# A change to a kernel

A Trainium2 kernel in raw Bass. Each change is traced through the code before it is run; then its result is given, and at the end why.

## The inputs

The reference program's inputs, by name, type and shape:

~~~text
x: float32 [6250, 128]
src: int32 [100000]
dst: int32 [100000]
edge_attr_16: float32 [100000, 16]
edge_attr_64: float32 [100000, 64]
edge_type_16: int32 [100000]
edge_weight: float32 [100000]
node_vec: float32 [6250]
L0_gnn_W_rel: float32 [3, 16, 128, 128]
L0_gnn_b_rel: float32 [3, 128]
L0_gnn_W_loop: float32 [3, 128, 128]
L0_gnn_W_gat: float32 [3, 128, 128]
L0_gnn_attn_l: float32 [3, 4, 32]
L0_gnn_attn_r: float32 [3, 4, 32]
L0_gnn_b_gat: float32 [3, 128]
L0_gnn_W_fuse: float32 [256, 128]
L0_gnn_b_fuse: float32 [128]
L0_gnn_W_gate: float32 [129, 128]
L0_gnn_b_gate: float32 [128]
L1_gnn_W1: float32 [128, 128]
L1_gnn_b1: float32 [128]
L1_gnn_g1: float32 [128]
L1_gnn_bt1: float32 [128]
L1_gnn_We1: float32 [256, 128]
L1_gnn_be1: float32 [128]
L1_gnn_We2: float32 [128, 1]
L1_gnn_be2: float32 [1]
L1_gnn_Wn1: float32 [128, 128]
L1_gnn_bn1: float32 [128]
L1_gnn_Wn2: float32 [128, 1]
L1_gnn_bn2: float32 [1]
L1_gnn_Wg: float32 [256, 128]
L1_gnn_bg: float32 [128]
L1_gnn_g2: float32 [128]
L1_gnn_bt2: float32 [128]
L2_gnn_W_lin: float32 [128, 128]
L2_gnn_W_edge: float32 [128, 16]
L2_gnn_att_src: float32 [1, 4, 32]
L2_gnn_att_dst: float32 [1, 4, 32]
L2_gnn_att_edge: float32 [1, 4, 32]
L2_gnn_bias: float32 [128]
L2_gnn_ln_gamma: float32 [128]
L2_gnn_ln_beta: float32 [128]
L3_gnn_Wt: float32 [1, 64]
L3_gnn_bt: float32 [64]
L3_gnn_Wq1: float32 [128, 128]
L3_gnn_bq1: float32 [128]
L3_gnn_Wk1: float32 [128, 128]
L3_gnn_bk1: float32 [128]
L3_gnn_Wv1: float32 [128, 128]
L3_gnn_bv1: float32 [128]
L3_gnn_We1: float32 [128, 128]
L3_gnn_Wskip1: float32 [128, 128]
L3_gnn_bskip1: float32 [128]
L3_gnn_Wq2: float32 [128, 128]
L3_gnn_bq2: float32 [128]
L3_gnn_Wk2: float32 [128, 128]
L3_gnn_bk2: float32 [128]
L3_gnn_Wv2: float32 [128, 128]
L3_gnn_bv2: float32 [128]
L3_gnn_We2: float32 [128, 128]
L3_gnn_Wskip2: float32 [128, 128]
L3_gnn_bskip2: float32 [128]
~~~

## The kernel

This version passes the check below. Parts that the changes do not touch are left out, as marked.

~~~python
from contextlib import ExitStack
import concourse.bass as bass
from concourse import mybir
F32 = mybir.dt.float32
BF16 = mybir.dt.bfloat16
I32 = mybir.dt.int32
U32 = mybir.dt.uint32
ALU = mybir.AluOpType
ACT = mybir.ActivationFunctionType
AX = mybir.AxisListType.X
P = 128
NODES, EDGES, D = 6250, 100000, 128
RELS, HEADS, DH = 16, 4, 32
NBINS = -(-NODES // P)
LAST = NODES - (NBINS - 1) * P
NB = 7
NSTEPS = NBINS // NB
EP = 125
EC = EDGES // EP
GT = 2
GE = GT * P
GPS = 4
ST = GPS * GT
NGROUPS = (EDGES + NBINS * (GE - 1)) // GE
NSUPER = -(-NGROUPS // GPS)
# ... lines 26 to 31 stand in the diff
ZW = HEADS * HZ
BIG = 1e30
LN_EPS = 1e-5
TWO_PI = 6.283185307179586
class Chain:
    def __init__(self, engine, sem, start=0):
        self.engine, self.sem, self.start, self.n = engine, sem, start, 0
    def link(self, ins):
        ins.then_inc(self.sem, 1)
        self.n += 1
        self.engine.wait_ge(self.sem, self.start + self.n)
    def end(self, per):
        assert self.n == per, self.n
def hold(engine, sem, value):
    if not isinstance(value, int) or value > 0:
        engine.wait_ge(sem, value)
def park(engine):
    engine.nop(nofuse=True)
# ... lines 50 to 63 left out
class Pass:
    def __init__(self, g, name):
        self.g, self.stack, self.name = g, ExitStack(), name
# ... lines 67 to 73 stand in the diff
                for used in self.used:
                    pool.sem_clear(used)
# ... lines 76 to 84 stand in the diff
        return self.used[-1]
def flip(pe, g, src, tile_ready, ready, flipped):
    pe.wait_ge(tile_ready, ready)
    for j in range(NB):
        ins = pe.transpose(g.bank[0][:, j * D:(j + 1) * D], src[:, j, :], g.ident[:, :])
    ins.then_inc(flipped, 1)
def keep_flipped(act, g, dst, flipped, value, kept):
    act.wait_ge(flipped, value)
    act.activation(flat(dst), g.bank[0][:, 0:NB * D], ACT.Copy).then_inc(kept, 1)
def product(pe, g, bank, pairs, made):
    for j in range(NB):
        for n, (tT, w) in enumerate(pairs):
            ins = pe.matmul(g.bank[bank][:, j * D:(j + 1) * D], tT[:, j, :], w,
                            start=n == 0, stop=n == len(pairs) - 1)
    ins.then_inc(made, 1)
# ... lines 100 to 146 left out
        dst_kept, rows_out, chain = p.semaphore("dst_kept"), p.semaphore("rows_out"), p.semaphore("chain")
# ... lines 148 to 282 left out
        made, gate_in, gate_made, chain = (p.semaphore("product_made"), p.semaphore("gate_in"), p.semaphore("gate_made"),
                                           p.semaphore("chain"))
# ... lines 285 to 318 left out
                def step(t):
                    hold(act, made, M * t)
                    keep_flipped(act, g, relT, flipped, F * t + 1, kept)
                    keep_flipped(act, g, gatT, flipped, F * t + 2, kept)
                    if gated:
                        act.wait_ge(made, M * t + 1)
                        keep_flipped(act, g, relT, flipped, F * t + 3, kept)
                        act.wait_ge(gate_in, t + 1)
                        act.activation(flat(gat), flat(rel), ACT.Sigmoid).then_inc(gate_made, 1)
                    if last:
                        deviation(act, stat, variance_ready, t + 1, deviation_ready)
# ... lines 330 to 373 left out
        made, bank_read, rows_ready, rows_out, chain = (p.semaphore("product_made"), p.semaphore("product_read"),
                                                        p.semaphore("rows_ready"), p.semaphore("rows_out"),
                                                        p.semaphore("chain"))
# ... lines 377 to 392 left out
                def step(t):
                    sp.wait_ge(rows_ready, t + 1)
                    park(sp)
                    sp.wait_ge(a_kept, t + 1)
                    park(sp)
                    sp.dma_start(tab[:, bins_of(t), :], row[:, :, :]).then_inc(rows_out, 16)
# ... lines 399 to 403 left out
                def step(t):
                    hold(pe, kept, 2 * t)
                    flip(pe, g, cur, tile_ready, t + 1, flipped)
                    pe.wait_ge(kept, 2 * t + 1)
                    hold(pe, bank_read, 2 * t)
                    product(pe, g, 1, [(curT, w1[:, :])], made)
                    flip(pe, g, hc, h_ready, t + 1, flipped)
                    pe.wait_ge(kept, 2 * t + 2)
                    hold(pe, a_kept, t)
                    product(pe, g, 2, [(curT, we1[:, 0, :])], made)
                    product(pe, g, 3, [(curT, we1[:, 1, :])], made)
# ... lines 415 to 417 left out
                def step(t):
                    hold(act, made, 3 * t)
                    keep_flipped(act, g, curT, flipped, 2 * t + 1, kept)
                    deviation(act, stat, variance_ready, t + 1, deviation_ready)
                    act.wait_ge(made, 3 * t + 1)
                    keep_flipped(act, g, curT, flipped, 2 * t + 2, kept)
                    act.wait_ge(made, 3 * t + 2)
                    hold(act, rows_out, 16 * t)
                    act.activation(row[:, :, D:2 * D], bank_tiles(g, 2), ACT.Copy).then_inc(a_kept, 1)
# ... lines 427 to 467 left out
        made, gate_in, gate_made, chain = (p.semaphore("product_made"), p.semaphore("gate_in"), p.semaphore("gate_made"),
                                           p.semaphore("chain"))
# ... lines 470 to 480 left out
                def step(t):
                    hold(pe, kept, 2 * t)
                    flip(pe, g, hc, tile_ready, 2 * t + 1, flipped)
                    pe.wait_ge(kept, 2 * t + 1)
                    flip(pe, g, ag, tile_ready, 2 * t + 2, flipped)
                    pe.wait_ge(kept, 2 * t + 2)
                    hold(pe, gate_in, t)
                    product(pe, g, 1, [(hT, wg[:, 0, :]), (aT, wg[:, 1, :])], made)
# ... lines 489 to 491 left out
                def step(t):
                    hold(act, made, t)
                    keep_flipped(act, g, hT, flipped, 2 * t + 1, kept)
                    keep_flipped(act, g, aT, flipped, 2 * t + 2, kept)
                    act.wait_ge(gate_in, t + 1)
                    act.activation(flat(gate), flat(gin), ACT.Sigmoid).then_inc(gate_made, 1)
                    deviation(act, stat, variance_ready, 2 * t + 1, deviation_ready)
                    deviation(act, stat, variance_ready, 2 * t + 2, deviation_ready)
# ... lines 500 to 527 left out
        bias, gamma, beta = (p.buffer(n, (P, D)) for n in ("bias", "gamma", "beta"))
        y, low, square, stat = p.buffer("y"), p.buffer("low"), p.buffer("square"), p.buffer("stat", (P, 4, NB))
        denom = p.buffer("denom", (P, NB, HEADS))
        loaded, low_ready, low_made, chain = (p.semaphore("weights_in"), p.semaphore("low_ready"), p.semaphore("low_made"),
                                              p.semaphore("chain"))
# ... lines 533 to 536 left out
                for tile, n in ((bias, "bias"), (gamma, "ln_gamma"), (beta, "ln_beta")):
# ... lines 538 to 541 left out
                def step(t):
                    deviation(act, stat, variance_ready, 2 * t + 1, deviation_ready)
                    act.wait_ge(low_ready, t + 1)
                    act.activation(flat(low), flat(low), ACT.Exp).then_inc(low_made, 1)
                    deviation(act, stat, variance_ready, 2 * t + 2, deviation_ready)
# ... lines 547 to 574 left out
        cur, curT, qs, row = p.buffer("cur"), p.buffer("curT"), p.buffer("qs"), p.buffer("row", (P, NB, D + ZW))
        loaded, tile_ready, flipped, kept = (p.semaphore("weights_in"), p.semaphore("tile_ready"), p.semaphore("flipped"),
                                             p.semaphore("kept"))
        made, taken, rows_ready, rows_out, chain = (p.semaphore("product_made"), p.semaphore("products_taken"),
                                                    p.semaphore("rows_ready"), p.semaphore("rows_out"), p.semaphore("chain"))
# ... lines 580 to 586 left out
                def step(t):
                    sp.wait_ge(rows_ready, t + 1)
                    park(sp)
                    sp.dma_start(tab[:, bins_of(t), :], row[:, :, :]).then_inc(rows_out, 16)
# ... lines 591 to 595 left out
                def step(t):
                    hold(pe, taken, t)
                    flip(pe, g, cur, tile_ready, t + 1, flipped)
                    pe.wait_ge(kept, t + 1)
                    for bank, n in ((1, "k"), (2, "v"), (3, "q"), (0, "skip")):
                        product(pe, g, bank, [(curT, w[n][:, :])], made)
# ... lines 602 to 604 left out
                def step(t):
                    hold(act, made, 4 * t)
                    keep_flipped(act, g, curT, flipped, t + 1, kept)
# ... lines 608 to 634 left out
def conv_close(g, last):
    nc = g.nc
    with Pass(g, f"close3{int(last)}") as p:
        y, square, stat = p.buffer("y"), p.buffer("square"), p.buffer("stat", (P, 4, NB))
        denom = p.buffer("denom", (P, NB, HEADS))
        chain, variance_ready, deviation_ready = (p.semaphore("chain"), p.semaphore("variance_ready"),
                                                  p.semaphore("deviation_ready"))
        written = p.semaphore("result_written")
        PER = ATTENDED_LINKS + (3 + NORM_LINKS if last else 1)
        with nc.Block() as block:
            if last:
# ... lines 646 to 649 left out
                def _(sp):
                    sp.wait_ge(chain, NSTEPS * PER)
                    full = (NBINS - 1) * P
                    sp.dma_start(g.out[0:full, :].rearrange("(b p) c -> p b c", p=P), g.x[:, 0:NBINS - 1, :]
                                 ).then_inc(written, 16)
                    sp.dma_start(g.out[full:NODES, :], g.x[0:LAST, NBINS - 1, :]).then_inc(written, 16)
                    sp.wait_ge(written, 32)
            @block.vector
            def _(v):
                def step(t):
# ... lines 660 to 666 left out
                        d.link(v.tensor_scalar(g.x[:, bins_of(t), :], y[:, :, :], 1.0, None, ALU.mult))
                    else:
# ... lines 669 to 684 stand in the diff
    return [engine.value_load(g.bin_row[0:1, bass.ds(u * GPS + k, 1)], min_val=0, max_val=NBINS - 1)
            for k in range(GPS)]
def make_onehot(v, g, u, onehot, onehot_made):
# ... lines 688 to 693 stand in the diff
    W = Z + ZW
# ... lines 695 to 710 stand in the diff
         sums_made, sums_taken, chain, cleared) = (p.semaphore(n) for n in (
             "ring_kept", "onehot_made", "onehot_flipped", "flipped_kept", "dst_spread", "parts_made",
             "parts_flipped", "parts_kept", "scores_spread", "group_scanned", "max_made", "max_spread", "arg_made",
             "weight_made", "rate_made", "rows_weighted", "sums_made", "sums_taken", "chain", "cleared"))
        if conv is not None:
            w_e = p.buffer("w_e", (P, D))
            feat = g.edge_score[:, :, :].rearrange("p t h -> p (t h)")[:, 0:2 * ST * P].rearrange(
# ... lines 718 to 756 stand in the diff
                    sp.dma_start(w_e[:, :], a[f"L3_gnn_We{conv}"]).then_inc(w_in, 16)
# ... lines 758 to 763 stand in the diff
                    load(0, 1)
                    with sp.Fori(1, NSUPER // 2) as q:
                        load(q, 0)
                        load(q, 1)
            @block.tensor
# ... lines 769 to 918 stand in the diff
                    for k in range(GPS):
                        now = g.top[:, bass.ds(bins[k], 1), :].rearrange("p b h -> p (b h)")
                        c.link(v.tensor_tensor(newmax[:, k, :], now, gmax[:, k, :], ALU.max))
                        c.link(v.tensor_tensor(fall[:, k, :], now, newmax[:, k, :], ALU.subtract))
                        ins = v.tensor_tensor(now, newmax[:, k, :], newmax[:, k, :], ALU.max)
                        if k < GPS - 1:
# ... lines 925 to 959 stand in the diff
    with Pass(g, "edges1") as p:
        rows, ring = p.buffer("rows", (P, 2, ST, W)), p.buffer("ring", (P, 2 * ST), U32)
        onehot = [p.buffer(f"onehot{s}", (P, ST, P)) for s in range(2)]
        flippedT = p.buffer("onehotT", (P, ST, P))
        we2, be2 = p.buffer("we2", (P, D)), p.buffer("be2", (P, 1))
        dot, gate = p.buffer("dot", (P, ST)), p.buffer("gate", (P, ST))
        wt, bt = p.buffer("wt", (P, 64)), p.buffer("bt", (P, 64))
        attrs, feat = p.buffer("attrs", (P, 2, ST * REC)), p.buffer("feat", (P, ST, P))
# ... lines 968 to 974 stand in the diff
         sums_made, sums_taken, chain, loaded, angle_made, cos_made, msg_copied, feat_flipped, featT_kept) = (
             p.semaphore(n) for n in (
# ... lines 977 to 979 left out
        flip_b, dst_b, feat_b, sum_b = g.bank[0], g.bank[1], g.bank[2], g.bank[3][:, 0:D]
        rec = g.rec.rearrange("(g p s) r -> p g (s r)", p=P, s=GT)
# ... lines 982 to 1005 stand in the diff
                load_row(sp, be2, a["L1_gnn_be2"], loaded)
                load_row(sp, wt, a["L3_gnn_Wt"].rearrange("o k -> (o k)"), loaded)
                load_row(sp, bt, a["L3_gnn_bt"], loaded)
                def load(q, s):
# ... lines 1010 to 1012 left out
                    sp.dma_start(attrs[:, s, :].rearrange("p (g r) -> p g r", g=GPS),
                                 rec[:, bass.ds(u * GPS, GPS), :]).then_inc(attrs_in[s], 16)
# ... lines 1015 to 1067 left out
            def _(act):
                act.wait_ge(loaded, 64)
                act.wait_ge(chain, 1)
                def one(q, s):
# ... lines 1072 to 1082 left out
                    act.activation(featT[:, s, :], feat_b[:, :], ACT.Copy).then_inc(featT_kept, 1)
                    act.wait_ge(dot_made, u + 1)
                    hold(act, rows_weighted, u)
                    act.activation(gate[:, :], dot[:, :], ACT.Sigmoid, bias=be2[:, 0:1]).then_inc(gate_made, 1)
# ... lines 1087 to 1092 left out
            def _(v):
# ... lines 1094 to 1097 left out
                def one(q, s):
                    u = q * 2 + s
# ... lines 1100 to 1106 stand in the diff
                    c.link(v.tensor_tensor(angle[:, :, :], rel[:, :].unsqueeze(2).to_broadcast(wide),
                                           wt[:, :].unsqueeze(1).to_broadcast(wide), ALU.mult))
# ... lines 1109 to 1148 left out
def program(nc, a, out):
    ctx = ExitStack()
    with ctx:
        def sb(name, shape, dt=F32):
            return ctx.enter_context(nc.sbuf_tensor(name, shape, dt))
# ... lines 1154 to 1156 left out
        def sem(name):
            counter[0] += 1
            return ctx.enter_context(nc.semaphore(f"{name}_{counter[0]}"))
        bank = [ctx.enter_context(nc.psum_tensor(f"bank{i}", [P, 1024], F32)) for i in range(4)]
# ... lines 1161 to 1163 left out
        table1 = dram("table1", [NBINS * P, 2 * D + 1])
# ... lines 1165 to 1168 left out
        identb = sb("identb", [P, P], BF16)
        ones = sb("ones", [P, P])
        before = sb("before", [P, P])
# ... lines 1172 to 1174 left out
        sel = sb("sel", [P, HEADS, P], BF16)
# ... lines 1176 to 1178 left out
        acc = sb("acc", [P, NBINS, D + ZW])
        top = sb("top", [P, NBINS, HEADS])
        dst = sb("dst", [P, NBINS, D])
        src_idx = sb("src_idx", [P, NTILES], U32)
# ... lines 1183 to 1412 left out
        with ExitStack() as ph:
# ... lines 1414 to 1427 left out
            with nc.Block() as block:
# ... lines 1429 to 1448 left out
                def _(v):
# ... lines 1450 to 1457 left out
                    def take(q, s):
                        k = q * 2 + s
                        r = buf[:, s, :].rearrange("p (t r) -> p t r", r=REC)
                        at = bass.ds(k * CT, CT)
# ... lines 1462 to 1471 left out
                        v.tensor_reduce(edge_score[:, at, :], prod[:, :, :, :], AX, ALU.add).then_inc(taken, 1)
# ... lines 1473 to 1478 left out
        g.nc, g.a, g.out, g.sem, g.bank, g.rec, g.edge_feat = nc, a, out, sem, bank, rec, edge_feat
        g.table0, g.table1, g.table2, g.table3 = table0, table1, table2, table3
# ... lines 1481 to 1488 stand in the diff
                              a["L0_gnn_attn_r"][layer].rearrange("h c -> (h c)"), layer)
            attention_edges(g, f"edges0{layer}", table0, rel_idx)
# ... lines 1491 to 1527 left out
~~~

## The check

Each version is built for the chip and then run in the instruction-level simulator with its race detector on. The run must end, and the outputs must be finite and agree with the reference within bounds. A version can fail by a data race, a semaphore race, a deadlock, NaN or inf, wrong values, a read of memory that it has not written, or a refusal by the build. The simulator fills memory that was never written with NaN and refuses most reads of bytes that still belong to an earlier tile.

## Change 1, to the kernel above

~~~diff
--- before.py
+++ after.py
@@ -26,6 +26,7 @@
 NGROUPS = NSUPER * GPS
 NTILES = NGROUPS * GT
 SLOTS = NTILES * P
+RING = 4
 REC = 64 + 16 + 4
 PLACE = 82 - 1
 HZ = DH + 1
@@ -67,7 +68,9 @@
         self.used = []
     def __enter__(self):
         return self
-    def __exit__(self, *_):
+    def __exit__(self, failed, *_):
+        if failed:
+            return
         with self.g.nc.Block() as block:
             @block.gpsimd
             def _(pool):
@@ -76,9 +79,10 @@
         self.stack.close()
     def buffer(self, name, shape=(P, NB, D), dt=F32):
         return self.stack.enter_context(self.g.nc.sbuf_tensor(f"{self.name}_{name}", list(shape), dt))
-    def gathers_before(self):
-        before = self.g.edge_passes * 16 * ST * NSUPER // 2
-        self.g.edge_passes += 1
+    def gathers_before(self, slots=RING):
+        before = list(self.g.seen)
+        for u in range(NSUPER):
+            self.g.seen[u % slots] += 16 * ST
         return before
     def semaphore(self, name):
         self.used.append(self.stack.enter_context(self.g.nc.semaphore(f"{self.name}_{name}")))
@@ -669,16 +673,22 @@
                         d.link(v.tensor_tensor(g.h[:, bins_of(t), :], y[:, :, :], skip, ALU.add))
                     d.end(PER)
                 steps(v, NSTEPS, step)
-def superblocks(engine, part_a, part_b):
-    part_a(0, 0)
-    part_a(0, 1)
-    part_b(0, 0)
-    with engine.Fori(0, (NSUPER - 2) // 2) as q:
-        part_a(q + 1, 0)
-        part_b(q, 1)
-        part_a(q + 1, 1)
-        part_b(q + 1, 0)
-    part_b((NSUPER - 2) // 2, 1)
+def superblocks(engine, step):
+    def full(q, s):
+        n, m = s + 2, s + 1
+        step((q + n // RING, n % RING), (q + m // RING, m % RING), (q, s))
+    step((0, 0), None, None)
+    step((0, 1), (0, 0), None)
+    for s in range(RING):
+        full(0, s)
+    with engine.Fori(1, (NSUPER - 2) // RING) as q:
+        for s in range(RING):
+            full(q, s)
+    end = (NSUPER - 2) // RING
+    step(None, (end, 1), (end, 0))
+    step(None, None, (end, 1))
+def number(qs):
+    return qs[0] * RING + qs[1]
 def tiles_of(u):
     return bass.ds(u * ST, ST)
 def load_bins(engine, g, u):
@@ -688,6 +698,26 @@
     v.tensor_tensor(onehot[:, :, :], g.place1[:, :].unsqueeze(1).to_broadcast([P, ST, P]),
                     g.places[:, tiles_of(u)].unsqueeze(2).to_broadcast([P, ST, P]), ALU.is_equal
                     ).then_inc(onehot_made, 1)
+def gather_rows(pool, g, table, index, ring, rows, ring_kept, sums_made, gathered):
+    def one(q, s):
+        u = q * len(rows) + s
+        hold(pool, sums_made, GPS * (u - len(rows) + 1))
+        hold(pool, ring_kept, u)
+        park(pool)
+        pool.tensor_copy(ring[:, s * ST:(s + 1) * ST], index[:, tiles_of(u)]).then_inc(ring_kept, 1)
+        pool.wait_ge(ring_kept, u + 1)
+        park(pool)
+        for j in range(ST):
+            pool.indirect_dma_start(out=rows[s][:, j, :], out_offset=None, in_=table,
+                                    in_offset=bass.IndirectOffsetOnAxis(ap=ring[:, s * ST + j:s * ST + j + 1], axis=0)
+                                    ).then_inc(gathered[s], 16)
+    for s in range(len(rows)):
+        one(0, s)
+    with pool.Fori(1, NSUPER // len(rows)) as q:
+        for s in range(len(rows)):
+            one(q, s)
+    for s in range(NSUPER % len(rows)):
+        one(NSUPER // len(rows), s)
 def attention_edges(g, name, table, index, scored_edges=False, conv=None):
     a, nc = g.a, g.nc
     Z = 0 if scored_edges else D
@@ -695,16 +725,20 @@
     A0 = 0 if conv is None and not scored_edges else Z
     ACC0 = D - Z + A0
     with Pass(g, name) as p:
-        rows, ring = p.buffer("rows", (P, 2, ST, W)), p.buffer("ring", (P, 2 * ST), U32)
-        onehot = [p.buffer(f"onehot{s}", (P, ST, P)) for s in range(2)]
+        spare = g.h[:, :, :].rearrange("p b c -> p (b c)")
+        rows = [spare[:, s * ST * W:(s + 1) * ST * W].rearrange("p (t c) -> p t c", c=W) for s in range(RING - 1)]
+        rows.append(p.buffer("rows3", (P, ST, W))[:, :, :])
+        ring = p.buffer("ring", (P, RING * ST), U32)
+        onehot = [p.buffer(f"onehot{s}", (P, ST, P)) for s in range(RING)]
         flippedT = [p.buffer(f"onehotT{s}", (P, ST, P)) for s in range(2)]
         maskT = [p.buffer(f"maskT{s}", (P, ST, P), BF16) for s in range(2)]
-        parts = [p.buffer(f"parts{s}", (P, ST, P), BF16) for s in range(2)]
+        parts = p.buffer("parts", (P, ST, P), BF16)
         partsT = [p.buffer(f"partsT{s}", (P, ST, P), BF16) for s in range(2)]
         score = [p.buffer(f"score{s}", (P, ST, HEADS)) for s in range(2)]
         rest = p.buffer("rest", (P, ST, HEADS))
         arg, weight = p.buffer("arg", (P, ST, HEADS)), p.buffer("weight", (P, ST, HEADS))
-        gmax, newmax, fall, rate = (p.buffer(n, (P, GPS, HEADS)) for n in ("gmax", "newmax", "fall", "rate"))
+        gmax, newmax, fall = (p.buffer(n, (P, GPS, HEADS)) for n in ("gmax", "newmax", "fall"))
+        rate = [p.buffer(f"rate{s}", (P, GPS, HEADS)) for s in range(2)]
         gathered, seen = g.gathered, p.gathers_before()
         (ring_kept, onehot_made, onehot_flipped, flipped_kept, dst_spread, parts_made, parts_flipped, parts_kept,
          scores_spread, group_scanned, max_made, max_spread, arg_made, weight_made, rate_made, rows_weighted,
@@ -718,39 +752,20 @@
                 "p (s c) -> p s c", s=2)
             feat_in = [p.semaphore(f"feat_in{s}") for s in range(2)]
             w_in, half_ready, half_taken = p.semaphore("w_in"), p.semaphore("half_ready"), p.semaphore("half_taken")
-            feat_used = p.semaphore("feat_used")
         flip_b = g.bank[0]
         partsT_b = flip_b[:, 0:512].bitcast(BF16)
         spread_b = [g.bank[1], g.bank[2]]
-        small_b = g.bank[3][:, 0:512]
+        small_b = g.bank[3][:, 0:2 * ST * HEADS]
         sum_b = g.bank[3][:, 512:512 + W - A0]
         dst_b, max_b = small_b[:, 0:ST * HEADS], small_b[:, ST * HEADS:2 * ST * HEADS]
         def hview(t):
             return t.rearrange("p (b h) -> p b h", h=HEADS)
         def zrows(s):
-            return rows[:, s, :, Z:Z + ZW].rearrange("p b (h z) -> p b h z", h=HEADS)
+            return rows[s][:, :, Z:Z + ZW].rearrange("p b (h z) -> p b h z", h=HEADS)
         with nc.Block() as block:
             @block.gpsimd
             def _(pool):
-                rows_used = sums_made
-                def one(q, s):
-                    u = q * 2 + s
-                    hold(pool, rows_used, GPS * (u - 1))
-                    hold(pool, ring_kept, u)
-                    park(pool)
-                    pool.tensor_copy(ring[:, s * ST:(s + 1) * ST], index[:, tiles_of(u)]).then_inc(ring_kept, 1)
-                    pool.wait_ge(ring_kept, u + 1)
-                    park(pool)
-                    for j in range(ST):
-                        pool.indirect_dma_start(
-                            out=rows[:, s, j, :], out_offset=None, in_=table,
-                            in_offset=bass.IndirectOffsetOnAxis(ap=ring[:, s * ST + j:s * ST + j + 1], axis=0)
-                            ).then_inc(gathered[s], 16)
-                one(0, 0)
-                one(0, 1)
-                with pool.Fori(1, NSUPER // 2) as q:
-                    one(q, 0)
-                    one(q, 1)
+                gather_rows(pool, g, table, index, ring, rows, ring_kept, sums_made, gathered)
             if conv is not None:
                 @block.sync
                 def _(sp):
@@ -758,6 +773,7 @@
                     def load(q, s):
                         u = q * 2 + s
                         hold(sp, half_ready, 2 * (u - 1))
+                        park(sp)
                         sp.dma_start(feat[:, s, :], g.edge_feat[:, bass.ds(u * (ST * P), ST * P)]
                                      ).then_inc(feat_in[s], 16)
                     load(0, 0)
@@ -769,150 +785,182 @@
             def _(pe):
                 if conv is not None:
                     pe.wait_ge(w_in, 16)
-                def part_a(q, s):
-                    u = q * 2 + s
+                def flip_onehot(n):
+                    u, s = number(n), n[1]
                     pe.wait_ge(onehot_made, u + 1)
                     hold(pe, parts_kept, u)
                     for j in range(ST):
                         ins = pe.transpose(flip_b[:, j * P:(j + 1) * P], onehot[s][:, j, :], g.ident[:, :])
                     ins.then_inc(onehot_flipped, 1)
+                def spread_dst(n):
+                    u, s = number(n), n[1] % 2
                     bins = load_bins(pe, g, u)
                     pe.wait_ge(flipped_kept, 2 * u + 2)
-                    if conv is None:
-                        hold(pe, parts_made, u)
-                        for j in range(ST):
-                            ins = pe.matmul(dst_b[:, j * HEADS:(j + 1) * HEADS], flippedT[s][:, j, :],
-                                            g.dst[:, bass.ds(bins[j // GT], 1), 0:HEADS].rearrange("p b c -> p (b c)"),
-                                            start=True, stop=True)
-                        ins.then_inc(dst_spread, 1)
-                    else:
-                        pe.wait_ge(feat_in[s], 16 * (q + 1))
-                        for half in range(2):
-                            hold(pe, half_taken, 2 * u + half)
-                            for j in range(ST // 2):
-                                tile = half * (ST // 2) + j
-                                pe.matmul(flip_b[:, j * P:(j + 1) * P], flippedT[s][:, tile, :],
-                                          g.dst[:, bass.ds(bins[tile // GT], 1), :].rearrange("p b c -> p (b c)"),
-                                          start=True, stop=True)
-                                ins = pe.matmul(flip_b[:, 512 + j * P:512 + (j + 1) * P],
-                                                feat[:, s, tile * P:(tile + 1) * P], w_e[:, :], start=True, stop=True)
-                            ins.then_inc(half_ready, 1)
+                    hold(pe, parts_made, u)
+                    hold(pe, arg_made, u - 1)
+                    for j in range(ST):
+                        ins = pe.matmul(dst_b[:, j * HEADS:(j + 1) * HEADS], flippedT[s][:, j, :],
+                                        g.dst[:, bass.ds(bins[j // GT], 1), 0:HEADS].rearrange("p b c -> p (b c)"),
+                                        start=True, stop=True)
+                    ins.then_inc(dst_spread, 1)
+                def spread_half(n, half, bins):
+                    u, s = number(n), n[1] % 2
+                    if half == 0:
+                        pe.wait_ge(flipped_kept, 2 * u + 2)
+                        pe.wait_ge(feat_in[s], 16 * (n[0] * (RING // 2) + (n[1] // 2 + 1)))
+                    hold(pe, half_taken, 2 * u + half)
+                    for j in range(ST // 2):
+                        tile = half * (ST // 2) + j
+                        pe.matmul(flip_b[:, j * P:(j + 1) * P], flippedT[s][:, tile, :],
+                                  g.dst[:, bass.ds(bins[tile // GT], 1), :].rearrange("p b c -> p (b c)"),
+                                  start=True, stop=True)
+                        ins = pe.matmul(flip_b[:, 512 + j * P:512 + (j + 1) * P],
+                                        feat[:, s, tile * P:(tile + 1) * P], w_e[:, :], start=True, stop=True)
+                    ins.then_inc(half_ready, 1)
+                def flip_parts(n):
+                    u, s = number(n), n[1] % 2
                     pe.wait_ge(parts_made, u + 1)
-                    if conv is not None:
-                        pe.wait_ge(half_taken, 2 * u + 2)
                     for j in range(ST):
-                        ins = pe.transpose(partsT_b[:, j * P:(j + 1) * P], parts[s][:, j, :], g.identb[:, :])
+                        ins = pe.transpose(partsT_b[:, j * P:(j + 1) * P], parts[:, j, :], g.identb[:, :])
                     ins.then_inc(parts_flipped, 1)
-                def part_b(q, s):
-                    u = q * 2 + s
-                    pe.wait_ge(parts_kept, u + 1)
-                    for k in range(GPS):
-                        hold(pe, group_scanned, GPS * u + k - 1)
-                        b = spread_b[k % 2]
-                        mask = maskT[s][:, k * GT:(k + 1) * GT, :].rearrange("p t c -> p (t c)")
-                        partT = partsT[s][:, k * GT:(k + 1) * GT, :].rearrange("p t c -> p (t c)")
-                        for half in range(2):
-                            pe.matmul(b[:, half * 512:(half + 1) * 512], g.identb[:, :],
-                                      mask.unsqueeze(1).to_broadcast([P, 2, GE]), start=True, stop=False,
-                                      skip_group_check=True)
-                            for hh in range(2):
-                                at = half * 512 + hh * GE
-                                ins = pe.matmul(b[:, at:at + GE], g.sel[:, half * 2 + hh, :], partT, start=False,
-                                                stop=True, skip_group_check=True)
-                        ins.then_inc(scores_spread, 1)
+                def spread_scores(m, k):
+                    u, s = number(m), m[1] % 2
+                    if k == 0:
+                        pe.wait_ge(parts_kept, u + 1)
+                    hold(pe, group_scanned, GPS * u + k - 1)
+                    b = spread_b[k % 2]
+                    mask = maskT[s][:, k * GT:(k + 1) * GT, :].rearrange("p t c -> p (t c)")
+                    partT = partsT[s][:, k * GT:(k + 1) * GT, :].rearrange("p t c -> p (t c)")
+                    for half in range(2):
+                        pe.matmul(b[:, half * 512:(half + 1) * 512], g.identb[:, :],
+                                  mask.unsqueeze(1).to_broadcast([P, 2, GE]), start=True, stop=False,
+                                  skip_group_check=True)
+                        for hh in range(2):
+                            at = half * 512 + hh * GE
+                            ins = pe.matmul(b[:, at:at + GE], g.sel[:, half * 2 + hh, :], partT, start=False,
+                                            stop=True, skip_group_check=True)
+                    ins.then_inc(scores_spread, 1)
+                def spread_max(m):
+                    u, s = number(m), m[1] % 2
                     pe.wait_ge(max_made, u + 1)
                     hold(pe, arg_made, u)
                     for j in range(ST):
                         ins = pe.matmul(max_b[:, j * HEADS:(j + 1) * HEADS], flippedT[s][:, j, :],
                                         newmax[:, j // GT, :], start=True, stop=True)
                     ins.then_inc(max_spread, 1)
-                    pe.wait_ge(rows_weighted, u + 1)
-                    for k in range(GPS):
-                        hold(pe, sums_taken, GPS * u + k)
-                        for j in range(k * GT, (k + 1) * GT):
-                            ins = pe.matmul(sum_b, onehot[s][:, j, :], rows[:, s, j, A0:W],
-                                            start=j == k * GT, stop=j == (k + 1) * GT - 1)
-                        ins.then_inc(sums_made, 1)
-                superblocks(pe, part_a, part_b)
+                def sum_group(o, k):
+                    u, s = number(o), o[1]
+                    if k == 0:
+                        pe.wait_ge(rows_weighted, u + 1)
+                    hold(pe, sums_taken, GPS * u + k)
+                    for j in range(k * GT, (k + 1) * GT):
+                        ins = pe.matmul(sum_b, onehot[s][:, j, :], rows[s][:, j, A0:W],
+                                        start=j == k * GT, stop=j == (k + 1) * GT - 1)
+                    ins.then_inc(sums_made, 1)
+                def step(n, m, o):
+                    if n:
+                        flip_onehot(n)
+                    if m:
+                        spread_scores(m, 0)
+                        spread_scores(m, 1)
+                    if o:
+                        sum_group(o, 0)
+                    if n:
+                        if conv is None:
+                            spread_dst(n)
+                        else:
+                            bins = load_bins(pe, g, number(n))
+                            spread_half(n, 0, bins)
+                    if o:
+                        sum_group(o, 1)
+                    if m:
+                        spread_scores(m, 2)
+                        spread_scores(m, 3)
+                    if n and conv is not None:
+                        spread_half(n, 1, bins)
+                    if o:
+                        sum_group(o, 2)
+                    if n:
+                        flip_parts(n)
+                    if o:
+                        sum_group(o, 3)
+                    if m:
+                        spread_max(m)
+                superblocks(pe, step)
             @block.scalar
             def _(act):
-                def part_a(q, s):
-                    u = q * 2 + s
-                    act.wait_ge(onehot_flipped, u + 1)
-                    hold(act, max_spread, u - 1)
-                    act.activation(flippedT[s][:, :, :].rearrange("p t c -> p (t c)"), flip_b[:, :], ACT.Copy
-                                   ).then_inc(flipped_kept, 1)
-                    hold(act, scores_spread, GPS * (u - 1))
-                    act.activation(maskT[s][:, :, :].rearrange("p t c -> p (t c)"), flip_b[:, :], ACT.Copy,
-                                   bias=-BIG, scale=BIG).then_inc(flipped_kept, 1)
-                    act.wait_ge(parts_flipped, u + 1)
-                    act.activation(partsT[s][:, :, :].rearrange("p t c -> p (t c)"), partsT_b[:, :], ACT.Copy
-                                   ).then_inc(parts_kept, 1)
-                def part_b(q, s):
-                    u = q * 2 + s
-                    act.wait_ge(max_made, u + 1)
-                    hold(act, sums_taken, GPS * u)
-                    act.activation(rate[:, :, :].rearrange("p k h -> p (k h)"),
-                                   fall[:, :, :].rearrange("p k h -> p (k h)"), ACT.Exp).then_inc(rate_made, 1)
-                    act.wait_ge(arg_made, u + 1)
-                    act.activation(weight[:, :, :].rearrange("p k h -> p (k h)"),
-                                   arg[:, :, :].rearrange("p k h -> p (k h)"), ACT.Exp).then_inc(weight_made, 1)
-                superblocks(act, part_a, part_b)
+                def step(n, m, o):
+                    if n:
+                        u, s = number(n), n[1] % 2
+                        act.wait_ge(onehot_flipped, u + 1)
+                        hold(act, max_spread, u - 1)
+                        act.activation(flippedT[s][:, :, :].rearrange("p t c -> p (t c)"), flip_b[:, :], ACT.Copy
+                                       ).then_inc(flipped_kept, 1)
+                        hold(act, scores_spread, GPS * (u - 1))
+                        act.activation(maskT[s][:, :, :].rearrange("p t c -> p (t c)"), flip_b[:, :], ACT.Copy,
+                                       bias=-BIG, scale=BIG).then_inc(flipped_kept, 1)
+                        act.wait_ge(parts_flipped, u + 1)
+                        act.activation(partsT[s][:, :, :].rearrange("p t c -> p (t c)"), partsT_b[:, :], ACT.Copy
+                                       ).then_inc(parts_kept, 1)
+                    if m:
+                        u, s = number(m), m[1] % 2
+                        act.wait_ge(max_made, u + 1)
+                        hold(act, sums_taken, GPS * (u - 1))
+                        act.activation(rate[s][:, :, :].rearrange("p k h -> p (k h)"),
+                                       fall[:, :, :].rearrange("p k h -> p (k h)"), ACT.Exp).then_inc(rate_made, 1)
+                        act.wait_ge(arg_made, u + 1)
+                        act.activation(weight[:, :, :].rearrange("p k h -> p (k h)"),
+                                       arg[:, :, :].rearrange("p k h -> p (k h)"), ACT.Exp).then_inc(weight_made, 1)
+                superblocks(act, step)
             @block.vector
             def _(v):
-                for s in range(2):
-                    v.memset(parts[s][:, :, :].rearrange("p t c -> p (t c)"), 0.0).then_inc(cleared, 1)
-                v.wait_ge(cleared, 2)
+                v.memset(parts[:, :, :].rearrange("p t c -> p (t c)"), 0.0).then_inc(cleared, 1)
+                v.wait_ge(cleared, 1)
                 LA = (3 if conv is not None or scored_edges else 2) + 3
-                LB = 4 * GPS
-                def start(u, part):
-                    if part == "a":
-                        return u * LA + (u - 1) * LB if not isinstance(u, int) or u else 0
-                    return u * LB + (u + 2) * LA
-                def start_b_last(u):
-                    return u * LB + NSUPER * LA
-                def part_a(q, s):
-                    u = q * 2 + s
-                    c = Chain(v, chain, start(u, "a"))
-                    hold(v, sums_made, GPS * (u - 1))
-                    make_onehot(v, g, u, onehot[s], onehot_made)
-                    v.wait_ge(gathered[s], seen + 16 * ST * (q + 1))
-                    sc = score[s][:, :, :]
+                LB = 3 * GPS
+                LC = GPS
+                def convolve_half(n, half, c):
+                    u, s = number(n), n[1]
+                    if half == 0:
+                        v.wait_ge(gathered[s], seen[s] + 16 * ST * (n[0] + 1))
+                    tiles = slice(half * (ST // 2), (half + 1) * (ST // 2))
+                    v.wait_ge(half_ready, 2 * u + half + 1)
+                    e = flip_b[:, 512:1024].rearrange("p (t c) -> p t c", c=D)
+                    qd = flip_b[:, 0:512].rearrange("p (t c) -> p t c", c=D)
+                    kr = rows[s][:, tiles, 0:D]
+                    zr = zrows(s)[:, tiles, :, 0:DH]
+                    v.tensor_tensor(zr, zr, e.rearrange("p t (h c) -> p t h c", h=HEADS), ALU.add)
+                    c.link(v.tensor_tensor(kr, kr, e, ALU.add))
+                    v.tensor_tensor(kr, kr, qd, ALU.mult).then_inc(half_taken, 1)
+                def score_parts(n, c):
+                    u, s = number(n), n[1]
+                    sc = score[s % 2][:, :, :]
                     if conv is None:
+                        v.wait_ge(gathered[s], seen[s] + 16 * ST * (n[0] + 1))
                         v.wait_ge(dst_spread, u + 1)
                         c.link(v.tensor_tensor(sc, zrows(s)[:, :, :, DH], hview(dst_b), ALU.add))
                         if scored_edges:
                             c.link(v.tensor_tensor(sc, sc, g.edge_score[:, tiles_of(u), :], ALU.add))
                         c.link(v.scalar_tensor_tensor(sc, sc, 0.2, sc, ALU.mult, ALU.max))
                     else:
-                        for half in range(2):
-                            tiles = slice(half * (ST // 2), (half + 1) * (ST // 2))
-                            v.wait_ge(half_ready, 2 * u + half + 1)
-                            e = flip_b[:, 512:1024].rearrange("p (t c) -> p t c", c=D)
-                            qd = flip_b[:, 0:512].rearrange("p (t c) -> p t c", c=D)
-                            kr = rows[:, s, tiles, 0:D]
-                            zr = zrows(s)[:, tiles, :, 0:DH]
-                            v.tensor_tensor(zr, zr, e.rearrange("p t (h c) -> p t h c", h=HEADS), ALU.add)
-                            c.link(v.tensor_tensor(kr, kr, e, ALU.add))
-                            v.tensor_tensor(kr, kr, qd, ALU.mult).then_inc(half_taken, 1)
                         v.wait_ge(half_taken, 2 * u + 2)
-                        c.link(v.tensor_reduce(sc, rows[:, s, :, 0:D].rearrange("p t (h c) -> p t h c", h=HEADS),
+                        c.link(v.tensor_reduce(sc, rows[s][:, :, 0:D].rearrange("p t (h c) -> p t h c", h=HEADS),
                                                AX, ALU.add))
-                    c.link(v.tensor_copy(parts[s][:, :, 0:4], sc))
-                    c.link(v.tensor_tensor(rest[:, :, :], sc, parts[s][:, :, 0:4], ALU.subtract))
-                    c.link(v.tensor_copy(parts[s][:, :, 4:8], rest[:, :, :]))
-                    v.tensor_tensor(parts[s][:, :, 8:12], rest[:, :, :], parts[s][:, :, 4:8], ALU.subtract
+                    hold(v, parts_flipped, u)
+                    c.link(v.tensor_copy(parts[:, :, 0:4], sc))
+                    c.link(v.tensor_tensor(rest[:, :, :], sc, parts[:, :, 0:4], ALU.subtract))
+                    c.link(v.tensor_copy(parts[:, :, 4:8], rest[:, :, :]))
+                    v.tensor_tensor(parts[:, :, 8:12], rest[:, :, :], parts[:, :, 4:8], ALU.subtract
                                     ).then_inc(parts_made, 1)
                     v.wait_ge(parts_made, u + 1)
-                    c.end(LA)
-                def part_b(q, s, final=False):
-                    u = q * 2 + s
-                    c = Chain(v, chain, start_b_last(u) if final else start(u, "b"))
+                def scan_group(m, k):
+                    u = number(m)
+                    v.wait_ge(scores_spread, GPS * u + k + 1)
+                    v.tensor_reduce(gmax[:, k, :], spread_b[k % 2][:, :].rearrange("p (h e) -> p h e", h=HEADS),
+                                    AX, ALU.max).then_inc(group_scanned, 1)
+                def update_max(m, c):
+                    u = number(m)
                     bins = load_bins(v, g, u)
-                    for k in range(GPS):
-                        v.wait_ge(scores_spread, GPS * u + k + 1)
-                        v.tensor_reduce(gmax[:, k, :], spread_b[k % 2][:, :].rearrange("p (h e) -> p h e", h=HEADS),
-                                        AX, ALU.max).then_inc(group_scanned, 1)
                     v.wait_ge(group_scanned, GPS * (u + 1))
                     hold(v, rate_made, u)
                     hold(v, max_spread, u)
@@ -925,35 +973,72 @@
                             c.link(ins)
                     ins.then_inc(max_made, 1)
                     v.wait_ge(max_made, u + 1)
+                def subtract_max(m):
+                    u, s = number(m), m[1]
                     v.wait_ge(max_spread, u + 1)
                     hold(v, weight_made, u)
-                    v.tensor_tensor(arg[:, :, :], score[s][:, :, :], hview(max_b), ALU.subtract
+                    v.tensor_tensor(arg[:, :, :], score[s % 2][:, :, :], hview(max_b), ALU.subtract
                                     ).then_inc(arg_made, 1)
+                def weigh_rows(m, c):
+                    u, s = number(m), m[1]
                     v.wait_ge(weight_made, u + 1)
                     c.link(v.tensor_scalar(zrows(s)[:, :, :, DH], weight[:, :, :], 1.0, None, ALU.min))
                     zr = zrows(s)[:, :, :, 0:DH]
                     v.tensor_tensor(zr, zr, zrows(s)[:, :, :, DH:HZ].to_broadcast([P, ST, HEADS, DH]), ALU.mult
                                     ).then_inc(rows_weighted, 1)
-                    v.wait_ge(rate_made, u + 1)
-                    for k in range(GPS):
-                        acc = g.acc[:, bass.ds(bins[k], 1), :]
-                        az = acc[:, :, D:D + ZW].rearrange("p b (h z) -> p (b h) z", h=HEADS)
-                        c.link(v.tensor_tensor(az, az, rate[:, k, :].unsqueeze(2).to_broadcast([P, HEADS, HZ]),
-                                               ALU.mult))
-                        v.wait_ge(sums_made, GPS * u + k + 1)
-                        part = acc[:, :, ACC0:D + ZW].rearrange("p b c -> p (b c)")
-                        v.tensor_tensor(part, part, sum_b, ALU.add).then_inc(sums_taken, 1)
-                        v.wait_ge(sums_taken, GPS * u + k + 1)
-                    c.end(LB)
-                part_a(0, 0)
-                part_a(0, 1)
-                part_b(0, 0)
-                with v.Fori(0, (NSUPER - 2) // 2) as q:
-                    part_a(q + 1, 0)
-                    part_b(q, 1)
-                    part_a(q + 1, 1)
-                    part_b(q + 1, 0)
-                part_b((NSUPER - 2) // 2, 1, final=True)
+                def take_sums(o, k, c, bins):
+                    u, s = number(o), o[1] % 2
+                    acc = g.acc[:, bass.ds(bins[k], 1), :]
+                    az = acc[:, :, D:D + ZW].rearrange("p b (h z) -> p (b h) z", h=HEADS)
+                    if k == 0:
+                        v.wait_ge(rate_made, u + 1)
+                    hold(v, sums_taken, GPS * u + k)
+                    c.link(v.tensor_tensor(az, az, rate[s][:, k, :].unsqueeze(2).to_broadcast([P, HEADS, HZ]),
+                                           ALU.mult))
+                    v.wait_ge(sums_made, GPS * u + k + 1)
+                    part = acc[:, :, ACC0:D + ZW].rearrange("p b c -> p (b c)")
+                    v.tensor_tensor(part, part, sum_b, ALU.add).then_inc(sums_taken, 1)
+                def step(n, m, o):
+                    if o is None:
+                        start = LA if m else 0
+                    else:
+                        start = 2 * LA + LB + number(o) * (LA + LB + LC)
+                        if m is None:
+                            start -= LA
+                    c = Chain(v, chain, start)
+                    if n:
+                        hold(v, sums_made, GPS * (number(n) - RING + 1))
+                        make_onehot(v, g, number(n), onehot[n[1]], onehot_made)
+                    if m:
+                        scan_group(m, 0)
+                        scan_group(m, 1)
+                    if o:
+                        bins = load_bins(v, g, number(o))
+                        take_sums(o, 0, c, bins)
+                    if n:
+                        if conv is None:
+                            score_parts(n, c)
+                        else:
+                            convolve_half(n, 0, c)
+                    if o:
+                        take_sums(o, 1, c, bins)
+                    if m:
+                        scan_group(m, 2)
+                        scan_group(m, 3)
+                    if n and conv is not None:
+                        convolve_half(n, 1, c)
+                        score_parts(n, c)
+                    if o:
+                        take_sums(o, 2, c, bins)
+                    if m:
+                        update_max(m, c)
+                    if o:
+                        take_sums(o, 3, c, bins)
+                    if m:
+                        subtract_max(m)
+                        weigh_rows(m, c)
+                    assert c.n == (LA if n else 0) + (LB if m else 0) + (LC if o else 0)
+                superblocks(v, step)
 def gated_edges(g):
     a, nc = g.a, g.nc
     W = 2 * D + 1
@@ -968,7 +1053,7 @@
         featT = p.buffer("featT", (P, 2, ST * P))
         rel, turns, half_pi = p.buffer("rel", (P, ST)), p.buffer("turns", (P, ST, 64)), p.buffer("half_pi", (P, 1))
         angle = p.buffer("angle", (P, ST, 64))
-        gathered, seen = g.gathered, p.gathers_before()
+        gathered, seen = g.gathered, p.gathers_before(2)
         attrs_in = [p.semaphore(f"attrs_in{s}") for s in range(2)]
         feat_out = [p.semaphore(f"feat_out{s}") for s in range(2)]
         (ring_kept, onehot_made, onehot_flipped, flipped_kept, dst_spread, dot_made, gate_made, rows_weighted,
@@ -982,24 +1067,8 @@
         with nc.Block() as block:
             @block.gpsimd
             def _(pool):
-                def one(q, s):
-                    u = q * 2 + s
-                    hold(pool, sums_made, GPS * (u - 1))
-                    hold(pool, ring_kept, u)
-                    park(pool)
-                    pool.tensor_copy(ring[:, s * ST:(s + 1) * ST], g.src_idx[:, tiles_of(u)]).then_inc(ring_kept, 1)
-                    pool.wait_ge(ring_kept, u + 1)
-                    park(pool)
-                    for j in range(ST):
-                        pool.indirect_dma_start(
-                            out=rows[:, s, j, :], out_offset=None, in_=g.table1,
-                            in_offset=bass.IndirectOffsetOnAxis(ap=ring[:, s * ST + j:s * ST + j + 1], axis=0)
-                            ).then_inc(gathered[s], 16)
-                one(0, 0)
-                one(0, 1)
-                with pool.Fori(1, NSUPER // 2) as q:
-                    one(q, 0)
-                    one(q, 1)
+                gather_rows(pool, g, g.table1, g.src_idx, ring, [rows[:, s, :, :] for s in range(2)], ring_kept,
+                            sums_made, gathered)
             @block.sync
             def _(sp):
                 load_row(sp, we2, a["L1_gnn_We2"].rearrange("k o -> (o k)"), loaded)
@@ -1100,7 +1169,7 @@
                     c = Chain(v, chain, u * L + 1)
                     hold(v, sums_made, GPS * (u - 1))
                     make_onehot(v, g, u, onehot[s], onehot_made)
-                    v.wait_ge(gathered[s], seen + 16 * ST * (q + 1))
+                    v.wait_ge(gathered[s], seen[s] + 16 * ST * (q + 1))
                     hold(v, cos_made, u)
                     c.link(v.tensor_tensor(rel[:, :], rows[:, s, :, 2 * D], g.rel_t[:, tiles_of(u)], ALU.subtract))
                     wide = [P, ST, 64]
@@ -1481,8 +1550,8 @@
         g.ident, g.identb, g.place1, g.sel = ident, identb, place1, sel
         g.x, g.h, g.acc, g.top, g.dst = x, h, acc, top, dst
         g.places, g.rel_t, g.edge_score, g.bin_row, g.tw_mean = places, rel_t, edge_score, bin_row, tw_mean
-        g.src_idx, g.edge_passes = src_idx, 0
-        g.gathered = [sem(f"gathered{s}") for s in range(2)]
+        g.src_idx, g.seen = src_idx, [0] * RING
+        g.gathered = [sem(f"gathered{s}") for s in range(RING)]
         for layer in range(3):
             attention_sources(g, f"source0{layer}", h if layer else x, a["L0_gnn_W_gat"][layer], False,
                               a["L0_gnn_attn_l"][layer].rearrange("h c -> (h c)"),
~~~

### Trace

1. Hunks in order.
 - `RING = 4`; `Pass.__exit__` returns early on an exception.
 - `gathers_before(slots)`: per-slot counts in `g.seen`.
 - `superblocks`: a three-stage `step(n, m, o)`, four steps per loop body.
 - `gather_rows`: a shared helper with `len(rows)` slots.
 - Buffers: three row slots lie in `g.h`, one is `rows3`; `onehot` x4, `parts` x1, `rate` x2; `small_b` narrowed to 64 columns; `feat_used` dropped; `park(sp)` added.
 - PE, ACT and vector streams rewritten as `step`.
 - `edges1` uses `gather_rows` and `seen[s]`; `g.gathered` has four semaphores.

2. Trip counts. NBINS = 49, (100000 + 49*255)//256 = 439, NSUPER = 110. The prologue handles n = 0 and 1, and `full(0, s)` n = 2..5. `Fori(1, 27)` has q = 1..26, with the last n = 4*26+5 = 109. Then end = 27: m = 109 with o = 108, then o = 109. Every number occurs once in each stage. In `gather_rows`, u = 0..3, then 4..107, then `NSUPER % 4` = 2 more: 108 and 109. With two slots the loop ends at 109 and the tail is empty.

3. Does the row scratch fit in `g.h`? W is at most 128+132 = 260, so three slots take 3*8*260 = 6240 of 49*128 = 6272 elements. The private slot is 8320 bytes against 16640 before. `onehot` adds 8192, `parts` drops 2048, `ring` and `rate` add 64 each: a net fall of 2048 bytes in the wide pass.

4. Who else needs `g.h` during these passes? The source pass reads `h if layer else x` before the edges. In conv, ACC0 = D, so columns 0:D of `acc` are not touched by the sums and the conv close writes `g.h` afresh. `edges1` keeps its own `rows`. Whether the layer-0 or layer-2 close reads the old h is in left-out lines; nothing printed shows such a read.

5. Gather counts. Slots 0 and 1 get 28 batches, slots 2 and 3 get 27; `for u in range(NSUPER): self.g.seen[u % slots] += 16 * ST` gives 3584 and 3456 per pass, and 7040 each for `edges1`. The wait `seen[s] + 16 * ST * (n[0] + 1)` is the full count, which the Trainium skill's DMA page requires. Can the next batch on a slot fill it early? `hold(pool, sums_made, GPS * (u - len(rows) + 1))` is 4(u-3): superblock u-4 is wholly summed, after its own gather wait. At u = 4 it is 4. No mixing, and the ring columns are free then too.

6. Vector chain totals. LA: plain 2+3 = 5, scored 6, conv 2+1+3 = 6. LB: 4*2 + 3 links in `update_max`, one in `weigh_rows`, 12 = 3*GPS. LC: one per `take_sums`, 4. Starts: step 0 at 0; step 1 at LA; o = 0 at 2LA+LB, the sum so far; o = 108 at 2LA+LB+108S; o = 109 subtracts the missing LA. All agree.

7. Reused slots, with n = u.
 - `onehot[u%4]`: `hold(v, sums_made, GPS * (number(n) - RING + 1))` covers u-4.
 - `flippedT[u%2]`: `max_spread` u-1 covers u-2. `maskT`, and `partsT` after it: `scores_spread` 4(u-1) covers u-2.
 - Single `parts`: `hold(v, parts_flipped, u)` waits for the transposes of u-1; columns 12 up stay zero.
 - `rate[m%2]`: `hold(act, sums_taken, GPS * (u - 1))` covers m-2.
 - `fall`, `newmax`, `arg`, `weight`: `rate_made`, `max_spread`, `weight_made`, `arg_made` in turn.
 - `score[n%2]` differs from `score[m%2]` in one step.

8. PSUM. `bank3` is 4 KiB: `small_b` lies in its first 2 KiB bank, `sum_b` in its second. Could PE write `dst_b` for u while the vector engine reads `max_b` for u-2? `hold(pe, arg_made, u - 1)` requires the subtraction of u-2 to be complete. At u = 2 it is 1. The reverse: `spread_max(m)` waits `max_made`, incremented after `score_parts(n)` has read `dst_b`. The Trainium skill's PSUM page says to guard by bank and quadrant; both pairs are guarded. `spread_b[k%2]` waits for `group_scanned` 4u+k-1, meaning k-2 has been read. `sum_b` alternates through `sums_taken` and `sums_made`.

9. Bank 0 in conv. The wait `half_taken, 2u+2` before `flip_parts` is gone. Is PE still ordered? The vector engine waits for `half_taken` 2u+2 in `score_parts` before incrementing `parts_made`, and PE waits for that. The halves wait for ACT through `flipped_kept` 2u+2; the next `flip_onehot` waits for `parts_kept` u. The feat wait is 16*(2*n[0] + n[1]//2 + 1), that is 16*(u//2+1). Feat reload: 2(u-1) halves, u-2 done.

10. Cycles, one middle step. PE: flip n, scores 0-1, sum 0, dst n, sum 1, scores 2-3, sum 2, flip parts, sum 3, max. Vector: onehot n, scans 0-1, take 0, parts n, take 1, scans 2-3, take 2, `update_max`, take 3, subtract, weigh. Each PE wait (`sums_taken` 4o+k, `group_scanned`, `parts_made`, `max_made`) meets a vector operation placed earlier, and the reverse holds. ACT needs `max_made` only after `partsT`; take 0 needs the rate of o from ACT's previous step. In conv, half 1 stands before sum 2 on PE and before take 2 on vector. No cycle; prologue holds are zero or negative and skipped.

11. `take_sums` dropped its trailing wait. Between takes, `hold(v, sums_taken, GPS * u + k)` replaces it, before `acc` is read. The final increment, 440, is waited for by nobody in the pass. The pass then leaves its `nc.Block()` and clears semaphores in another Block. The old code depended on that boundary for ordering engines, but what it drains is not printed, so some risk stays.

12. Operands: views of `g.h` step one row in dim 0 and are contiguous in each tile, legal for DMA, PE and vector. More `value_load` registers are live on the vector engine (o and m at once, eight loads per loop body); the register limit is not printed.

13. Forecast: no printed fault. The riskiest new access is `dst_b` beside `max_b` in one bank, closed by `hold(pe, arg_made, u - 1)`. Remaining doubts are a hidden later read of `g.h`, the unawaited last `sums_taken`, and registers. A pass is expected.

Verdict before the run: it passes the check (chance of passing: 75 in 100).

### Result

The version passed the check.

## Why change 1 passed

A near version failed with a data race:

~~~text
PsumBankConflict: PSUM bank conflict (core 0): DVE READ(bank3) and the earlier PE WRITE(bank3) both use PSUM bank 6, partitions 0-31, and nothing orders them: the earlier instruction is PE instruction #457 and engine DVE is only synchronized with PE instructions through #449.
Prior Instruction I-1988 :  PE Matmult out=[dt.float32@bank3_set+476:[[1024, 128], [1, 4]]] in=[dt.float32@dst_set:R[PE_tmp_1985][[6272, 128], [1, 4]], dt.float32@edges00_onehotT0_set+896:[[1024, 128], [1, 128]]] start_tensor_calc=True stop_tensor_calc=True tile_size=(128, 128) tile_position=(0, 0)  update:S[edges00_dst_spread]++1
[cut]
~~~

From that version to this one:

~~~diff
--- before.py
+++ after.py
@@ -756,6 +756,6 @@
         partsT_b = flip_b[:, 0:512].bitcast(BF16)
         spread_b = [g.bank[1], g.bank[2]]
-        sum_b = [g.bank[3][:, 512 * n:512 * n + W - A0] for n in range(2)]
-        small_b = g.bank[3][:, 512 - 2 * ST * HEADS:512]
+        small_b = g.bank[3][:, 0:2 * ST * HEADS]
+        sum_b = g.bank[3][:, 512:512 + W - A0]
         dst_b, max_b = small_b[:, 0:ST * HEADS], small_b[:, ST * HEADS:2 * ST * HEADS]
         def hview(t):
@@ -798,4 +798,5 @@
                     pe.wait_ge(flipped_kept, 2 * u + 2)
                     hold(pe, parts_made, u)
+                    hold(pe, arg_made, u - 1)
                     for j in range(ST):
                         ins = pe.matmul(dst_b[:, j * HEADS:(j + 1) * HEADS], flippedT[s][:, j, :],
@@ -852,7 +853,7 @@
                     if k == 0:
                         pe.wait_ge(rows_weighted, u + 1)
-                    hold(pe, sums_taken, GPS * u + k - 1)
+                    hold(pe, sums_taken, GPS * u + k)
                     for j in range(k * GT, (k + 1) * GT):
-                        ins = pe.matmul(sum_b[k % 2], onehot[s][:, j, :], rows[s][:, j, A0:W],
+                        ins = pe.matmul(sum_b, onehot[s][:, j, :], rows[s][:, j, A0:W],
                                         start=j == k * GT, stop=j == (k + 1) * GT - 1)
                     ins.then_inc(sums_made, 1)
@@ -997,5 +998,5 @@
                     v.wait_ge(sums_made, GPS * u + k + 1)
                     part = acc[:, :, ACC0:D + ZW].rearrange("p b c -> p (b c)")
-                    v.tensor_tensor(part, part, sum_b[k % 2], ALU.add).then_inc(sums_taken, 1)
+                    v.tensor_tensor(part, part, sum_b, ALU.add).then_inc(sums_taken, 1)
                 def step(n, m, o):
                     if o is None:
~~~

The place that could most easily have broken is `bank3`. On PE, `spread_dst(n)` follows `sum_group(o, 0)` and does not wait for `take_sums(o, 0)`. On the vector engine `take_sums(o, 0)` waits for `sums_made` and stands before `score_parts(n)`, which waits for `dst_spread`. So the read of the sum and the write of `dst_b` may overlap.

They are safe because `sum_b = g.bank[3][:, 512:512 + W - A0]` lies in the second 2 KiB bank and `small_b = g.bank[3][:, 0:2 * ST * HEADS]` in the first. In that second bank `hold(pe, sums_taken, GPS * u + k)` keeps the next sum behind the last read.

The near version put `sum_b[0]` at columns 0 to 259 and `small_b` at 448 to 511, in one bank. The message's write at +476 is tile 7 of `dst_b` (448 + 28). The DVE read is likely `take_sums` at k = 0: being synchronized through #449 fits the end of `sum_group(o, 0)`, with eight matmuls after it up to #457.

The rule is in the message and in the Trainium skill's PSUM page: two engines may not touch the same bank and quadrant unordered, even at disjoint columns.

On a chip. No chip run of this version is shown, and a pass in the simulator leaves that open.

The trace in hindsight. The forecast was right. Step 8 decided it by placing `small_b` and `sum_b` in different banks, though it never set the read in `take_sums` against `spread_dst`.

Step 13 credits the wrong line: "closed by `hold(pe, arg_made, u - 1)`". That order already follows: `sum_group(o, 0)` waits for `rows_weighted` u-1, which needs `weight_made` and so `arg_made` u-1. The separate banks matter.

Step 10, "prologue holds are zero or negative and skipped", is false: at n = 1 `hold(pe, parts_kept, u)` waits for 1.

Step 12, "eight loads per loop body", is false: eight per step, 32 over four steps.

Steps 4, 11 and 12 rested on unprinted lines or limits; in the simulator the result settles the doubts about `g.h`, the last `sums_taken` and registers.

To carry over. When a change reorders PE and vector work or repacks PSUM, list the buffers in each bank and check every PE write against every vector read there, disjoint columns included; where nothing orders the two, they need a wait, or separate banks or quadrants.
